# A change to a kernel

A Trainium2 kernel in raw Bass. Each change is traced through the code before it is run; then its result is given, and at the end why.

## The inputs

From the reference program:

~~~python
kernel_name = 'mk_lm_tower_d2_tok_ids768_r4_0ce7c9'
~~~

The reference program's inputs, by name, type and shape:

~~~text
x: int32 [4, 1024]
L0_tok_weight: float32 [192, 50257]
L0_attn_W_qkv: float32 [12, 16, 48]
L0_attn_b_qkv: float32 [12, 48]
L0_attn_W_out: float32 [192, 192]
L0_attn_b_out: float32 [192]
L0_ffn_router_w: float32 [192, 8]
L0_ffn_router_b: float32 [8]
L0_ffn_w1: float32 [8, 192, 512]
L0_ffn_w2: float32 [8, 192, 512]
L0_ffn_w3: float32 [8, 512, 192]
L1_attn_w_qkv: float32 [576, 192]
L1_attn_b_qkv: float32 [576]
L1_attn_w_proj: float32 [192, 192]
L1_attn_b_proj: float32 [192]
L1_attn_projection: float32 [64, 16]
L1_ffn_w_router: float32 [8, 192]
L1_ffn_expert_bias: float32 [8]
L1_ffn_Wg: float32 [8, 384, 192]
L1_ffn_Wu: float32 [8, 384, 192]
L1_ffn_Wd: float32 [8, 192, 384]
L1_ffn_sg: float32 [384, 192]
L1_ffn_su: float32 [384, 192]
L1_ffn_sd: float32 [192, 384]
~~~

## The kernel

This version passes the check below. Parts that the changes do not touch are left out, as marked.

~~~python
from contextlib import ExitStack, contextmanager
import numpy as np
import concourse.bass as bass
from concourse import mybir
F32 = mybir.dt.float32
BF16 = mybir.dt.bfloat16
I32 = mybir.dt.int32
U32 = mybir.dt.uint32
ALU = mybir.AluOpType
ACT = mybir.ActivationFunctionType
AX = mybir.AxisListType
P = 128
D = 192
DB = D - P
B, S = 4, 1024
T = B * S
NT = T // P
CT = 4
CHUNK = CT * P
TB = S // P
H, HD = 12, 16
# ... lines 22 to 36 left out
START = 1
# ... lines 38 to 76 left out
        last = nc.vector.bn_stats(stats[:, j, :], tile)
# ... lines 78 to 80 left out
        last = nc.vector.bn_aggr(mv[:, j, :], stats[:, j, :])
# ... lines 82 to 90 left out
        last = nc.vector.tensor_scalar(normed[:, j, :], tile, mv[:, j, 0:1], tmp[:, j:j + 1],
                                       ALU.subtract, ALU.mult)
# ... lines 93 to 108 left out
    main, rest, order = ((s.q_main, s.q_rest, Q_STACK), (s.k_main, s.k_rest, K_STACK))[which]
    for k, part in enumerate(order):
        stack, row = (main, odd * DB + k * HD) if k < MAIN else (rest, odd * DB + (k - MAIN) * HD)
# ... lines 112 to 121 left out
    cols = slice(u * CHUNK, (u + 1) * CHUNK)
    for r, (src, which, row) in enumerate(((slice(0, P), 0, 0), (slice(0, P), 1, 0),
                                           (slice(0, DB), 0, P), (slice(DB, P), 1, P))):
        n = src.stop - src.start
        dst = s.qk_parts[which, :, bass.ds(b * D + row, n), cols]
        sp.dma_start(dst.rearrange("c r t -> r c t"),
                     s.qk_split[src, u, min(r, 2), :, :]).then_inc(s.parts_sent[u], 16)
def embed_and_project(nc, a, s):
    with ExitStack() as ctx:
        new_sem = s.semaphores
        def sb(name, shape, dt=F32):
            return ctx.enter_context(nc.sbuf_tensor("ep_" + name, shape, dt))
        h, v_nat, ps = s.h, s.v_nat, s.psum
# ... lines 135 to 149 left out
        rest = sb("rest", [P, 2, 3, CHUNK])
        parts = s.qk_split
        m = sems(new_sem, "ep_ids ep_weights ep_ones ep_ident ep_qk_ps ep_v_left ep_link ep_pool_link ep_rest")
        two = {n: [new_sem(f"ep_{n}{u}") for u in range(2)] for n in
               ("var", "std", "xn", "xt_ps", "xt", "v_ps", "high", "middle")}
# ... lines 155 to 283 left out
        def _(pe):
# ... lines 285 to 298 left out
            for c in range(CHUNKS):
# ... lines 300 to 311 left out
                for half in range(2):
                    pe.wait_ge(m["ep_v_left"], START + 2 * c)
                    for j in range(2):
                        toks = slice((2 * half + j) * P, (2 * half + j + 1) * P)
# ... lines 316 to 319 left out
def softmax_attention(nc, a, s):
    with ExitStack() as ctx:
        new_sem = s.semaphores
        def sb(name, shape, dt=F32):
            return ctx.enter_context(nc.sbuf_tensor("sa_" + name, shape, dt))
        ps, v_nat, attn = s.psum, s.v_nat, s.attn
        HALF = 512
        SLOTS = 3
        OUT = 4 + SLOTS
        STEPS = 2 * TB
        W = 32
        IT = HALF // P
# ... lines 332 to 338 left out
        inv = sb("inv", [P, 2, IT, GH])
        turned = sb("turned", [P, 2, HALF])
# ... lines 341 to 343 left out
        max_dram = nc.dram_tensor("max_rows_dram", [NG, GH * TB, P], BF16, kind="Internal").ap()
# ... lines 345 to 348 left out
        ring_full = [new_sem(f"sa_ring_full{r}") for r in range(SLOTS)]
        ring_free = [new_sem(f"sa_ring_free{r}") for r in range(SLOTS)]
# ... lines 351 to 365 left out
        PAIRS = GH // 2 * TB
        ROWS = PAIRS + 2
        before = pairs_of(0, 0, PAIRS) + pairs_of(1, 0, 2) + ["rows"] + pairs_of(1, 2, AHEAD)
# ... lines 369 to 387 left out
        order = [u for n, st in steps for u in split_units(n, st)[:2] + tail_units(n, st) + split_units(n, st)[2:]]
# ... lines 389 to 394 left out
        def load_max(sp, g, b):
            sp.dma_start(max_dram[g], max_rows[:, g, :]).then_inc(max_stored[g], 16)
            sp.wait_ge(max_stored[g], START + 16 * (b + 1))
            rows = max_dram[g].rearrange("(o s u k) t -> u o s (k t)", o=1, u=2, k=TB)
            for odd in range(2):
                row = odd * DB + MAX_ROW
# ... lines 401 to 421 left out
        def _(pool):
# ... lines 423 to 427 left out
            for odd in range(2):
                row = odd * DB + MAX_ROW
# ... lines 430 to 452 left out
            def divide(n, half):
                b, g = divmod(n, NG)
                pool.wait_ge(inv_done, START + 2 * n + half + 1)
                heads = turned[:, half, :].rearrange("p (i s w) -> p i s w", s=GH, w=W)
                dst = attn[:, b * TB + half * IT:b * TB + (half + 1) * IT, g * GD:(g + 1) * GD]
                nc.gpsimd.tensor_tensor(dst.rearrange("p i (s d) -> p i s d", s=GH), heads[:, :, :, 0:HD],
                                        inv[:, half].unsqueeze(3).to_broadcast([P, IT, GH, HD]), ALU.mult
                                        ).then_inc(out_done, 1)
# ... lines 461 to 470 left out
        def _(dve):
# ... lines 472 to 482 left out
            def invert(n, half):
                dve.wait_ge(*taken(("out", n, half)))
                heads = turned[:, half, :].rearrange("p (i s w) -> p i s w", s=GH, w=W)
                nc.vector.reciprocal(inv[:, half], heads[:, :, :, HD]).then_inc(inv_done, 1)
# ... lines 487 to 516 left out
        def _(act):
# ... lines 518 to 526 left out
            def copy_out(n, half):
                act.wait_ge(pv_done[n % NG], START + STEPS * (n // NG) + TB * (half + 1))
                nc.scalar.copy(out_t[:, half, :], ps[:, OUT, :]).then_inc(out_copied[half], 1)
# ... lines 530 to 576 left out
        def _(pe):
            def scores(n, st, pair):
# ... lines 579 to 587 left out
                for odd in range(2):
                    rows = main_rows_of(odd)
                    nc.tensor.matmul(ps[:, 2 * pair + odd, :], k_main[rows, g, pair, keys], q_main[rows, g, pair, queries],
                                     start=True, stop=False)
                for odd in range(2):
                    rows = rest_rows_of(odd)
# ... lines 594 to 596 left out
            def produce(unit, r, k):
# ... lines 598 to 605 left out
                if kind == "max":
                    hd, qt, half = unit[2:]
                    rows = main_rows_of(hd % 2)
                    last = nc.tensor.matmul(ps[:, 4 + r, :], q_main[rows, g, hd // 2, qt * P:(qt + 1) * P],
                                            k_main[rows, g, hd // 2, half * 512:(half + 1) * 512], start=True, stop=True)
                elif kind == "rows":
                    heads = row_max[:, g].rearrange("p s t -> p (s t)")
# ... lines 613 to 632 left out
            def differences_of(i, n, p, qt):
# ... lines 634 to 643 left out
                for keys, first in ((k_main[:, n, p, 0:HALF], True), (k_neg[:, n, p, :], False)):
                    for odd in range(2):
                        rows = main_rows_of(odd)
# ... lines 647 to 651 left out
                for odd in range(2):
                    rows = main_rows_of(odd)
# ... lines 654 to 656 left out
            def turn_first_rows(i):
                pe.wait_ge(max_done[0], START + 1)
                pe.wait_ge(relus, START + sum(j <= i - 2 for j in joins))
                heads = row_max[:, 0].rearrange("p s t -> p (s t)")
# ... lines 661 to 680 left out
def close_attention(nc, a, s):
    with ExitStack() as ctx:
        new_sem = s.semaphores
        def sb(name, shape, dt=F32):
            return ctx.enter_context(nc.sbuf_tensor("ca_" + name, shape, dt))
        h, attn, ps = s.h, s.attn, s.psum
        RB = DB + 1
        wo_a, wo_b, wr_a, wr_b = s.wo_a, s.wo_b, s.wr_a, s.wr_b
        rows_ta = sb("rows_ta", [P, 2, CHUNK])
        rows_tb = sb("rows_tb", [DB + 1, 2, CHUNK])
# ... lines 691 to 704 left out
        W = s.COLS
        logits_t = sb("logits_t", [P, 2, P])
        def tiles_of(c, first=0, n=CT):
            return slice(c * CT + first, c * CT + first + n)
        def x2_cols(u, w, rows_of=slice(0, P), j=0, n=CHUNK):
# ... lines 710 to 723 left out
        def _(dve):
# ... lines 725 to 727 left out
            def copy_x2(c):
# ... lines 729 to 731 left out
                rows_of = slice(0, DB)
# ... lines 733 to 759 left out
        def _(act):
            def copy_rows(c):
                act.wait_ge(rows_ps, START + c + 1)
                if c >= 2:
                    act.wait_ge(out_ps, START + 2 * (c - 1))
                nc.scalar.copy(rows_ta[:, c % 2, :], ps[:, PS_A, :]).then_inc(rows_act, 1)
                nc.scalar.copy(rows_tb[0:DB, c % 2, :], ps[0:DB, PS_B, :]).then_inc(rows_act, 1)
# ... lines 767 to 789 left out
        def _(pe):
# ... lines 791 to 795 left out
            def transpose_rows(c):
                if c:
                    pe.wait_ge(rows_act, START + 2 * c)
                transposes(attn[:, tiles_of(c), :], PS_A, PS_B).then_inc(rows_ps, 1)
# ... lines 800 to 805 left out
            def project_out(c):
# ... lines 807 to 810 left out
                for half in range(2):
                    for j in range(2):
                        toks = slice((2 * half + j) * P, (2 * half + j + 1) * P)
# ... lines 814 to 850 left out
class SharedExpert:
# ... lines 852 to 864 left out
    def units(self, first, last):
# ... lines 866 to 872 left out
def up_loads(tiles, up_a, up_b):
    full, half = tiles
    return [(full[:, 0], up_a[:, 0]), (full[0:DB, 1], up_a[DB:P, 1]), (full[DB:P, 1], up_b[:, 1]),
            (half[DB:P], up_b[:, 0]), (half[0:DB], up_a[0:DB, 1])]
def shared_up(nc, pe, s, n):
    sh, ps = s.shared, s.psum
# ... lines 879 to 881 left out
    cols = slice(f * P, (f + 1) * P)
# ... lines 883 to 889 left out
    sh, ps = s.shared, s.psum
# ... lines 891 to 896 left out
        last = nc.tensor.matmul(ps[:, y + j // 2, j % 2 * D:(j % 2 + 1) * D], sh.g[:, n % 2, j * P:(j + 1) * P],
                                sh.down[:, f, :], start=(f == 0 and j % 2 == 0), stop=(f == sh.PARTS - 1),
                                skip_group_check=True)
    last.then_inc(sh.down_done, 1)
def shared_silu(nc, act, s, n):
    sh, ps = s.shared, s.psum
# ... lines 903 to 905 left out
def shared_product(nc, dve, s, n):
    sh, ps = s.shared, s.psum
    dve.wait_ge(sh.silu_done, START + n + 1)
    dve.wait_ge(sh.up_ps, START + n + 1)
    dve.wait_ge(sh.down_done, START + n - 1 if n else START)
    nc.vector.tensor_tensor(sh.g[:, n % 2, :], sh.silu[:, n % 2, :], ps[:, sh.banks(n)[1], :], ALU.mult
                            ).then_inc(sh.g_done, 1)
def shared_add(nc, dve, s, chunk):
    sh, ps = s.shared, s.psum
    y = sh.banks(chunk * sh.PARTS)[2]
    dve.wait_ge(sh.down_done, START + sh.PARTS * (chunk + 1))
    for half in range(2):
# ... lines 918 to 920 left out
def kept_y(s, chunk):
    first = NT * D // 2 + (chunk - SHARED_IN_CLOSE) * CT * D
    return s.attn[:].rearrange("p t d -> p (t d)")[:, first:first + CT * D]
def keep_y(nc, act, s, chunk):
    sh, ps = s.shared, s.psum
    y = sh.banks(chunk * sh.PARTS)[2]
    act.wait_ge(sh.down_done, START + sh.PARTS * (chunk + 1))
    for half in range(2):
# ... lines 929 to 938 left out
def route(nc, a, s, layer, k_top):
    with ExitStack() as ctx:
        new_sem = s.semaphores
        def sb(name, shape, dt=F32):
            return ctx.enter_context(nc.sbuf_tensor(f"ro{layer}_" + name, shape, dt))
# ... lines 944 to 946 left out
        ROWS = KT * P
        ps = s.psum
# ... lines 949 to 1187 left out
def experts(nc, a, s, layer, k_top, x_tokens, y_rows, out):
    with ExitStack() as ctx:
        new_sem = s.semaphores
        def sb(name, shape, dt=F32):
            return ctx.enter_context(nc.sbuf_tensor(f"ex{layer}_" + name, shape, dt))
        F = (F0, F1)[layer]
        FC = F // P
        PAIRS = blocks_of(k_top) // 2
        ROWS = k_top * T
        ps = s.psum
# ... lines 1198 to 1212 left out
        if layer == 1:
            BUFS = 4
            rows = s.attn[:].rearrange("p (b k j) d -> p b k j d", b=BUFS, k=k_top)
# ... lines 1216 to 1268 left out
        def _(sp):
            def load(c):
                if c >= BUFS:
                    sp.wait_ge(mixed, START + c - BUFS + 1)
                toks = y_rows[0:ROWS, :].rearrange("(k t p) d -> p k t d", p=P, t=NT)
# ... lines 1274 to 1411 left out
        def _(pe):
# ... lines 1413 to 1422 left out
            def transpose_x(k):
# ... lines 1424 to 1426 left out
                for u in range(2):
                    for v in range(2):
                        part = 2 * u + v
# ... lines 1430 to 1432 left out
            def half_rows(k):
                pe.wait_ge(xt_done, START + k + 1)
                pe.wait_ge(w_b_done, START + 2 * (k + 1))
                for u in blocks_in(k):
                    if not isinstance(k, int) or k > 0:
                        pe.wait_ge(g_done, START + 2 * (k - 1) + u + 1)
                    for c in range(FC):
                        cols = slice(c * P, (c + 1) * P)
# ... lines 1441 to 1490 left out
            with pe.Fori(1, PAIRS - 2) as k:
                step(k, True)
            step(PAIRS - 2, True)
            step(PAIRS - 1, False)
            if layer == 1:
                pe.wait_ge(g_done, START + 2 * PAIRS - 1)
                pe.wait_ge(y_done, y_taken(PAIRS - 1, 0))
                shared(behind)
def relu_attention_and_close(nc, a, s, y_rows):
    with ExitStack() as ctx:
        new_sem = s.semaphores
# ... lines 1502 to 1510 stand in the diff
        R = 32
# ... lines 1512 to 1517 stand in the diff
        half_bias = sb("half_bias", [P, 3])
        first_root = sb("first_root", [P, 1])
        stats = sb("stats", [P, 2, CT, 6])
        mv = sb("mv", [P, 2, CT, 2])
        var_eps = sb("var_eps", [P, 2, CT])
# ... lines 1523 to 1525 left out
        xt = sb("xt", [P, 2, 2, CHUNK])
        qk = sb("qk", [P, 2, 3, CHUNK])
        q_feat = sb("q_feat", [P, PAIRS, 2, CHUNK])
        k_feat = s.work[:, 0:H * CHUNK].rearrange("p (u n c) -> p u n c", u=2, n=PAIRS)
# ... lines 1530 to 1539 stand in the diff
        rows_tb = sb("rows_tb", [DB + 1, 2, CHUNK])
        x2 = s.x2
        W = s.COLS
        logits_t = sb("logits_t", [P, 2, P])
        stats2 = sb("stats2", [P, CT, 6])
# ... lines 1545 to 1549 left out
        ones_row, chain2, var2, std2_done, x2_done = (new_sem("rc_" + n) for n in (
            "ones", "chain", "var", "std", "x2"))
        weights, out_weights = s.relu_weights, s.out_weights
        (halved, zeroed, chain, mixed, var, ln_std, normed, xt_full, xt_done, accumulated, ctx_copied,
         context_ready) = (new_sem("ra_" + n) for n in (
             "halved", "zeroed", "chain", "mixed", "var", "std", "normed", "xt_full", "xt",
             "accumulated", "ctx_copied", "context_ready"))
        ring_full, ring_free = ([new_sem(f"ra_{n}{i}") for i in range(SLOTS)] for n in ("ring_full", "ring_free"))
        block = ctx.enter_context(nc.Block(no_gpsimd_drain=True))
# ... lines 1559 to 1565 stand in the diff
            order += [("kf", c, p) for p in range(PA)]
            if c and c % 2 == 0:
# ... lines 1568 to 1580 stand in the diff
        at, taken = {}, [0] * SLOTS
        for n, unit in enumerate(order + closing):
            slot = n % SLOTS if n < len(order) else (n - len(order)) % FEWER
            at[unit] = (slot, taken[slot])
            taken[slot] += 1
        def bank(unit):
            return at[unit][0]
        def full(unit):
            return ring_full[bank(unit)], START + at[unit][1] + 1
        def left(unit):
            return ring_free[bank(unit)], START + at[unit][1] + 1
        @block.sync
        def _(sp):
            def load_rows(c):
                if c >= 2:
                    sp.wait_ge(mixed, START + c - 1)
                sp.dma_start(rows[:, c % 2], y_rows[c * CHUNK:(c + 1) * CHUNK, :].rearrange("(t p) d -> p t d", p=P)
# ... lines 1598 to 1604 left out
            for c in range(CHUNKS):
                sp.wait_ge(x2_done, START + c + 1)
                sp.dma_start(tokens[:, c * CT:(c + 1) * CT, :], x2[:, c % 2]).then_inc(s.x_saved[c % 2], 16)
        WEIGHTS = 14 * 16
        @block.gpsimd
# ... lines 1610 to 1615 stand in the diff
            link = Chain(dve, chain)
            nc.vector.memset(rows_tb[DB:DB + 1, :, :], 1.0).then_inc(ones_row, 1)
            dve.wait_ge(weights, START + WEIGHTS)
            nc.vector.tensor_scalar(half_bias[:], bias[:], NORM, None, ALU.mult).then_inc(halved, 1)
            def close_experts(c):
                dve.wait_ge(landed[c % 2], START + 16 * (c // 2 + 1))
                for j in range(CT):
                    t = c * CT + j
                    last = nc.vector.scalar_tensor_tensor(h[:, t, :], rows[:, c % 2, j, :], s.gate[:, 0, t:t + 1],
                                                          h[:, t, :], ALU.mult, ALU.add)
# ... lines 1626 to 1641 left out
            def add_out(c):
                for i in range(2):
                    unit = ("po", c, i)
                    dve.wait_ge(*full(unit))
                    tiles = h[:, c * CT + 2 * i:c * CT + 2 * i + 2, :]
                    nc.vector.tensor_tensor(tiles, tiles, ps[:, bank(unit), 0:2 * D].rearrange("p (t d) -> p t d", d=D),
                                            ALU.add).then_inc(ring_free[bank(unit)], 1)
            def statistics2(c):
                for i in range(2):
                    dve.wait_ge(*left(("po", c, i)))
                layer_norm_stats(nc, dve, link2, tiles_of(c), stats2, mv2, var_eps2[:], var2)
            def normalise2(c):
                dve.wait_ge(std2_done, START + c + 1)
                if c >= 2:
                    dve.wait_ge(*full(("x2", c - 2, 1)))
                    dve.wait_ge(s.x_saved[c % 2], START + 16 * (c // 2))
                layer_norm_apply(nc, link2, tiles_of(c), x2[:, c % 2], mv2, var_eps2[:], std2[:], tmp2[:]
                                 ).then_inc(x2_done, 1)
            def features(unit, dst):
                dve.wait_ge(*full(unit))
                nc.vector.tensor_scalar(dst, ps[:, bank(unit), :], 0.0, KERNEL_EPS, ALU.max, ALU.add
                                        ).then_inc(ring_free[bank(unit)], 1)
            def read_context(b):
# ... lines 1665 to 1671 stand in the diff
                link(last)
                for lo, part, cols in halves:
                    heads = v_bias[part, :].rearrange("p (n l d) -> p n l d", l=HEADS, d=HD)[:, :, lo, :]
# ... lines 1675 to 1705 stand in the diff
                for p in range(PA):
                    features(("kf", c, p), k_feat[:, c % 2, p, :])
                if c and c % 2 == 0:
                    read_context(c // 2 - 1)
                if c + 2 < CHUNKS:
                    statistics(c + 2)
                if c >= 3:
                    statistics2(c - 3)
                for p in range(PA, PAIRS):
                    features(("kf", c, p), k_feat[:, c % 2, p, :])
# ... lines 1716 to 1736 stand in the diff
            add_out(C7)
            statistics2(C7)
            shared_product(nc, dve, s, 3)
            normalise2(C7)
            shared_product(nc, dve, s, 4)
            shared_product(nc, dve, s, 5)
            shared_add(nc, dve, s, 1)
        @block.scalar
        def _(act):
            nc.scalar.activation(first_root[:], s.ident[:, 0:1], ACT.Sqrt)
# ... lines 1747 to 1750 left out
            def copy_xt(c, w):
                act.wait_ge(xt_full, START + 2 * c + w + 1)
                nc.scalar.copy(xt[:, c % 2, w, :], ps[:, PS_X, :]).then_inc(xt_done, 1)
            def copy_qk(c):
                for r in range(3):
                    unit = ("qk", c, r)
                    act.wait_ge(*full(unit))
                    nc.scalar.activation(qk[:, c % 2, r, :], ps[:, bank(unit), :], ACT.Identity,
                                         bias=half_bias[:, r:r + 1], scale=NORM).then_inc(ring_free[bank(unit)], 1)
            def copy_v(c):
                for i in range(2):
                    unit = ("v", c, i)
                    act.wait_ge(*full(unit))
                    nc.scalar.copy(v[:, c % 2, i].rearrange("p n d -> p (n d)"), ps[:, bank(unit), 0:2 * D]
                                   ).then_inc(ring_free[bank(unit)], 1)
# ... lines 1766 to 1778 stand in the diff
                    act.wait_ge(*full(unit))
                    nc.scalar.copy(sh.xt[:, w, c * CHUNK:(c + 1) * CHUNK], ps[:, bank(unit), :]
                                   ).then_inc(ring_free[bank(unit)], 1)
            def take_logits(c):
                unit = ("lg", c, 0)
                act.wait_ge(*full(unit))
                if c >= 2:
                    act.wait_ge(*full(("lt", c - 2, 0)))
                nc.scalar.copy(logits_t[:, c % 2, :], ps[:, bank(unit), 0:P]).then_inc(ring_free[bank(unit)], 1)
            def copy_logits(c):
                unit = ("lt", c, 0)
                act.wait_ge(*full(unit))
                nc.scalar.copy(s.logits[:, c * CT:(c + 1) * CT, :],
                               ps[:, bank(unit), 0:P].rearrange("p (t w) -> p t w", w=W)[:, :, 0:E]
                               ).then_inc(ring_free[bank(unit)], 1)
# ... lines 1794 to 1802 left out
            for c in range(CHUNKS):
                if c + 1 < CHUNKS:
                    copy_qk(c + 1)
                if c + 2 < CHUNKS:
                    root(c + 2)
                if c >= 3:
# ... lines 1809 to 1822 stand in the diff
                    nc.scalar.copy(ctx_t[:].rearrange("p n c -> p (n c)"), ps[:, PS_C, 0:3 * P]).then_inc(ctx_copied, 1)
                if c + 2 < CHUNKS:
                    copy_xt(c + 2, 1)
                if c >= 3:
                    take_logits(c - 3)
            shared_silu(nc, act, s, 0)
# ... lines 1829 to 1840 stand in the diff
            root2(C7)
            shared_silu(nc, act, s, 4)
            take_logits(C6)
            copy_x2(C7)
            copy_logits(C6)
            shared_silu(nc, act, s, 5)
            take_logits(C7)
            copy_logits(C7)
        @block.tensor
        def _(pe):
            pe.wait_ge(weights, START + WEIGHTS)
            def claim(units):
                for unit in units:
                    pe.wait_ge(ring_free[bank(unit)], START + at[unit][1])
# ... lines 1855 to 1861 left out
            def project_qk(c):
                units = [("qk", c, r) for r in range(3)]
# ... lines 1864 to 1869 left out
                nc.tensor.matmul(dst[0], w_half[HIGH, 0, :], xt[HIGH, c % 2, 1, :], start=False, stop=True
                                 ).then_inc(ring_full[bank(units[0])], 1)
                nc.tensor.matmul(dst[1], w_half[LOW, 1, :], xt[LOW, c % 2, 0, :], start=False, stop=True
                                 ).then_inc(ring_full[bank(units[1])], 1)
                nc.tensor.matmul(dst[2], w_half[HIGH, 2, :], xt[HIGH, c % 2, 1, :], start=True, stop=False)
                nc.tensor.matmul(dst[2], w_full[:, 2, :], x[0], start=False, stop=True
                                 ).then_inc(ring_full[bank(units[2])], 1)
            def project_v(c):
                units = [("v", c, i) for i in range(2)]
                claim(units)
                even, odd = (ps[:, bank(unit), :] for unit in units)
                for n in range(2):
                    cols = slice(n * D, (n + 1) * D)
# ... lines 1883 to 1889 left out
                for unit, ins in zip(units, last):
                    ins.then_inc(ring_full[bank(unit)], 1)
            def of_pair(p, k):
                if p < PA:
                    rows_of = slice(p * R, (p + 1) * R)
                    return rows_of, feat_a[rows_of, p * P:(p + 1) * P], 1 if k else 0
                i = p - PA
                rows_of = slice(k * DB + i * R, k * DB + (i + 1) * R)
                return rows_of, feat_b[rows_of, k, i * P:(i + 1) * P], 2
            def q_features(c, pairs):
                claim([("qf", c, p) for p in pairs])
                for p in pairs:
                    rows_of, feat, r = of_pair(p, 0)
                    unit = ("qf", c, p)
                    nc.tensor.matmul(ps[:, bank(unit), :], feat, qk[rows_of, c % 2, r, :], start=True, stop=True
                                     ).then_inc(ring_full[bank(unit)], 1)
            def k_features(c, pairs):
                for r in range(3):
                    pe.wait_ge(*left(("qk", c, r)))
                claim([("kf", c, p) for p in pairs])
                for j in range(CT):
                    toks = slice(j * P, (j + 1) * P)
                    for p in pairs:
                        rows_of, feat, r = of_pair(p, 1)
                        unit = ("kf", c, p)
                        ins = nc.tensor.matmul(ps[:, bank(unit), toks], qk[rows_of, c % 2, r, toks], feat,
                                               start=True, stop=True)
                        if j == CT - 1:
                            ins.then_inc(ring_full[bank(unit)], 1)
            def accumulate(c):
                b, u = divmod(c, 2)
                for i in range(2):
                    pe.wait_ge(*left(("v", c, i)))
# ... lines 1923 to 1929 stand in the diff
                    first, final = u == 0 and j == 0, u == 1 and j == CT - 1
                    toks = slice(j * P, (j + 1) * P)
                    value = v[:, u, j % 2, j // 2, :]
                    for n in range(2 * PAIRS):
                        i, group = n % 4, n // 4
                        p, w = (n, value[:, n * R:(n + 1) * R]) if n < PAIRS else (n - PAIRS, ones_v[:])
                        last = nc.tensor.matmul(ps[i * R:(i + 1) * R, PS_C, group * P:(group + 1) * P], w,
                                                k_feat[:, u, p, toks], start=first and group == 0, stop=final,
# ... lines 1938 to 1940 left out
            def turn_context(b):
                unit = ("ct", b, 0)
                pe.wait_ge(ctx_copied, START + b + 1)
                claim([unit])
                for n in range(3):
                    last = nc.tensor.transpose(ps[:, bank(unit), n * P:(n + 1) * P], ctx_t[:, n, :], s.ident[:])
                last.then_inc(ring_full[bank(unit)], 1)
            def outputs(c):
                b, u = divmod(c, 2)
# ... lines 1950 to 1966 stand in the diff
                    for unit, part in zip(units, cols):
                        ins = nc.tensor.transpose(ps[0:part.stop - part.start, bank(unit), j * P:(j + 1) * P],
# ... lines 1969 to 1979 stand in the diff
            def project_out(c):
# ... lines 1981 to 1988 stand in the diff
                    for j in range(2):
                        toks = slice((2 * i + j) * P, (2 * i + j + 1) * P)
                        dst = ps[:, bank(unit), j * D:(j + 1) * D]
                        nc.tensor.matmul(dst, rows_ta[:, c % 2, toks], wo_a[:], start=True, stop=False)
                        last = nc.tensor.matmul(dst, rows_tb[:, c % 2, toks], wo_b[:], start=False, stop=True)
                    last.then_inc(ring_full[bank(unit)], 1)
            def compute_logits(c):
                for w in range(2):
                    pe.wait_ge(*left(("x2", c, w)))
                unit = ("lg", c, 0)
                claim([unit])
                for w, rows_of, router in ((0, slice(0, P), wr_a), (1, HIGH, wr_b)):
                    for j in range(CT):
                        toks = slice(c * CHUNK + j * P, c * CHUNK + (j + 1) * P)
                        last = nc.tensor.matmul(ps[j * W:(j + 1) * W, bank(unit), 0:P], router[rows_of],
                                                sh.xt[rows_of, w, toks], start=(w == 0), stop=(w == 1))
                last.then_inc(ring_full[bank(unit)], 1)
            def turn_logits(c):
                pe.wait_ge(*left(("lg", c, 0)))
                unit = ("lt", c, 0)
                claim([unit])
                nc.tensor.transpose(ps[:, bank(unit), 0:P], logits_t[:, c % 2, :], s.ident[:]
                                    ).then_inc(ring_full[bank(unit)], 1)
# ... lines 2012 to 2017 left out
            for c in range(CHUNKS):
# ... lines 2019 to 2023 left out
                k_features(c, range(PA, PAIRS))
# ... lines 2025 to 2028 left out
                q_features(c, range(PA))
                if c + 1 < CHUNKS:
                    project_v(c + 1)
                if c + 2 < CHUNKS:
                    transpose(c + 2, 0)
                q_features(c, range(PA, PAIRS))
# ... lines 2035 to 2041 stand in the diff
                if c >= 2:
                    project_out(c - 2)
                if c >= 3:
                    compute_logits(c - 3)
            pe.wait_ge(sh.loaded, START + 16 * sh.LOADS)
# ... lines 2047 to 2049 left out
            turn_context(B - 1)
            turn_logits(C5 - 1)
            transpose_x2(C5)
            outputs(C6)
            for slot in range(FEWER, SLOTS):
# ... lines 2055 to 2068 stand in the diff
            transpose_x2(C6)
            shared_down(nc, pe, s, 3)
            shared_up(nc, pe, s, 4)
            compute_logits(C6)
            transpose_x2(C7)
            shared_down(nc, pe, s, 4)
            turn_logits(C6)
            shared_up(nc, pe, s, 5)
            compute_logits(C7)
            shared_down(nc, pe, s, 5)
            turn_logits(C7)
class Stores:
    PA = 4
    COLS = 32
    def relu_tiles(self, sb):
        pairs = H // 2
# ... lines 2085 to 2141 left out
def expert_weights(nc, a, s, layer):
    up_a, up_b, down = (a[f"e{layer}_{n}"] for n in ("up_a", "up_b", "down"))
    F = up_a.shape[3]
    with ExitStack() as ctx:
        def sb(name, shape):
            return ctx.enter_context(nc.sbuf_tensor(f"w_e{layer}_{name}", shape, F32))
# ... lines 2148 to 2154 left out
def tower(nc, a, out):
    with ExitStack() as ctx:
        def sb(name, shape, dt=F32):
            return ctx.enter_context(nc.sbuf_tensor(name, shape, dt))
# ... lines 2159 to 2161 left out
        s.psum = ctx.enter_context(nc.psum_tensor("psum", [P, 8, 512], F32))
        s.h = sb("h", [P, NT, D])
        s.attn = sb("attn", [P, NT, D])
        s.ident = sb("ident", [P, P])
# ... lines 2166 to 2180 left out
        for n, started in enumerate(lasting + sem.waiting):
# ... lines 2182 to 2187 left out
        with (nc.sbuf_tensor("v_nat", [P, NT, D], F32) as s.v_nat,
              nc.sbuf_tensor("q_main", [P, NG, GH // 2, S], BF16) as s.q_main,
              nc.sbuf_tensor("q_rest", [P, NG, GH // 2, S], BF16) as s.q_rest,
              nc.sbuf_tensor("k_main", [P, NG, GH // 2, S], BF16) as s.k_main,
              nc.sbuf_tensor("k_rest", [P, NG, GH // 2, S], BF16) as s.k_rest,
              nc.sbuf_tensor("qk_split", [P, 2, 3, PARTS, CHUNK], BF16) as s.qk_split):
# ... lines 2194 to 2204 left out
        with ExitStack() as layer:
            def shared_sb(name, shape):
                return layer.enter_context(nc.sbuf_tensor("sh_" + name, shape, F32))
# ... lines 2208 to 2215 left out
            s.x2 = layer.enter_context(nc.sbuf_tensor("x2_1", [P, 2, CT, D], F32))
# ... lines 2217 to 2226 left out
def _layouts(x, L0_tok_weight, L0_attn_W_qkv, L0_attn_b_qkv, L0_attn_W_out, L0_attn_b_out, L0_ffn_router_w,
# ... lines 2228 to 2231 left out
    def rows_of(w, n):
        full = np.zeros((n * P, w.shape[-1]), f)
# ... lines 2234 to 2236 left out
    for hd in range(H):
        at = slice(hd * HD, (hd + 1) * HD)
# ... lines 2239 to 2290 left out
~~~

## The check

Each version is built for the chip and then run in the instruction-level simulator with its race detector on. The run must end, and the outputs must be finite and agree with the reference within bounds. A version can fail by a data race, a semaphore race, a deadlock, NaN or inf, wrong values, a read of memory that it has not written, or a refusal by the build. The simulator fills memory that was never written with NaN and refuses most reads of bytes that still belong to an earlier tile.

## Change 1, to the kernel above

~~~diff
--- before.py
+++ after.py
@@ -1502,9 +1502,6 @@
         def sb(name, shape, dt=F32):
             return ctx.enter_context(nc.sbuf_tensor("ra_" + name, shape, dt))
         h, attn, ps, sh = s.h, s.attn, s.psum, s.shared
-        V1 = HD + 1
-        HH = H // 2
-        PH = 3
         HEADS = 2
         PAIRS = H // HEADS
         PA = 4
@@ -1512,6 +1509,7 @@
         NORM = float(HD) ** -0.25
         SLOTS = 6
         PS_X, PS_C = 6, 7
+        ZEROED = 4
         LOW, HIGH = slice(0, DB), slice(DB, P)
         w_full, w_half, wv_full, wv_half = s.w_full, s.w_half, s.wv_full, s.wv_half
         v_bias, bias, feat_a, feat_b = s.v_bias, s.relu_bias, s.feat_a, s.feat_b
@@ -1530,10 +1528,13 @@
         v = sb("v", [P, 2, 2, 2, D])
         ones_v = sb("ones_v", [P, R])
         ctx_t = sb("ctx_t", [P, 3, P])
-        context = sb("context", [P, 2, PH, HH * V1])
+        context = sb("context", [P, PAIRS, R])
+        sums = sb("sums", [P, PAIRS * R])
+        spread = sb("spread", [P, D])
         k_sums = sb("k_sums", [P, PAIRS, HD])
         biased = sb("biased", [P, PAIRS, HD])
-        inv = sb("inv", [P, 2, 2, H])
+        inv = sb("inv", [P, P])
+        turned = attn[:].rearrange("p t d -> p (t d)")[:, 0:4 * CHUNK].rearrange("p (u n c) -> p u n c", u=2, c=CHUNK)
         rows = sb("rows", [P, 2, CT, D], BF16)
         wo_a, wo_b, wr_a, wr_b = s.wo_a, s.wo_b, s.wr_a, s.wr_b
         rows_ta = sb("rows_ta", [P, 2, CHUNK])
@@ -1559,7 +1560,8 @@
         def front(c):
             return [("qk", c, r) for r in range(3)], [("v", c, i) for i in range(2)]
         def close_units(c, names):
-            return [(n, c, i) for n in names for i in range(1 if n in ("lg", "lt") else 2)] if c >= 0 else []
+            count = {"lg": 1, "lt": 1, "x2": 2, "po": 2, "out": 3, "iv": CT}
+            return [(n, c, i) for n in names for i in range(count[n])] if c >= 0 else []
         order = sum(front(0), [])
         for c in range(CHUNKS):
             qk_units, v_units = front(c + 1) if c + 1 < CHUNKS else ([], [])
@@ -1568,13 +1570,13 @@
                 order.append(("ct", c // 2 - 1, 0))
             order += qk_units + [("kf", c, p) for p in range(PA, PAIRS)] + close_units(c - 4, ["lt"])
             if c >= 2:
-                order += [("out", c - 2, i) for i in range(2)]
+                order += close_units(c - 2, ["out"])
             order += [("qf", c, p) for p in range(PA)] + v_units + [("qf", c, p) for p in range(PA, PAIRS)]
-            order += close_units(c - 3, ["x2"]) + close_units(c - 2, ["rows"]) + close_units(c - 2, ["po"]) + close_units(c - 3, ["lg"])
+            order += close_units(c - 3, ["x2"]) + close_units(c - 2, ["iv", "po"]) + close_units(c - 3, ["lg"])
         C5, C6, C7 = range(CHUNKS - 3, CHUNKS)
         closing = [("ct", B - 1, 0)]
-        for names, c in ((["lt"], C5 - 1), (["x2"], C5), (["out"], C6), (["out"], C7), (["rows"], C6), (["lg"], C5),
-                         (["po"], C6), (["lt"], C5), (["rows"], C7), (["po"], C7), (["x2"], C6), (["lg"], C6),
+        for names, c in ((["lt"], C5 - 1), (["x2"], C5), (["out", "iv"], C6), (["out"], C7), (["lg"], C5),
+                         (["po"], C6), (["lt"], C5), (["iv"], C7), (["po"], C7), (["x2"], C6), (["lg"], C6),
                          (["x2"], C7), (["lt"], C6), (["lg"], C7), (["lt"], C7)):
             closing += close_units(c, names)
         FEWER = 4
@@ -1610,6 +1612,8 @@
         def _(pool):
             s.semaphores.clear_past()
             nc.gpsimd.memset(context[:], 0.0).then_inc(zeroed, 1)
+            nc.gpsimd.memset(sums[:], 0.0).then_inc(zeroed, 1)
+            nc.gpsimd.memset(spread[:], 0.0).then_inc(zeroed, 1)
             nc.gpsimd.memset(ones_v[:], 1.0).then_inc(zeroed, 1)
         @block.vector
         def _(dve):
@@ -1665,7 +1669,7 @@
                 unit = ("ct", b, 0)
                 got = ps[:, bank(unit), 0:3 * P].rearrange("p (w n r) -> p w n r", w=2, r=R)
                 dve.wait_ge(*full(unit))
-                dve.wait_ge(zeroed, START + 2)
+                dve.wait_ge(zeroed, START + ZEROED)
                 halves = [(lo, slice(lo * M_FEAT, (lo + 1) * M_FEAT), slice(lo * HD, (lo + 1) * HD)) for lo in range(HEADS)]
                 for lo, part, cols in halves:
                     last = nc.vector.tensor_copy(k_sums[part], got[part, 1, :, cols])
@@ -1675,31 +1679,39 @@
                     last = nc.vector.tensor_tensor(biased[part], k_sums[part], heads, ALU.mult)
                 link(last)
                 for lo, part, cols in halves:
-                    for p in range(PH):
-                        at = (HEADS * p + lo) * V1
-                        nc.vector.tensor_copy(context[part, :, p, at + HD:at + V1], k_sums[part, p::PH, 0:1])
-                        last = nc.vector.tensor_tensor(context[part, :, p, at:at + HD], got[part, 0, p::PH, cols],
-                                                       biased[part, p::PH, :], ALU.add)
+                    for first, pairs in ((0, PAIRS), (H, PAIRS), (2 * H, PA)):
+                        places = slice(first + lo, first + lo + (pairs - 1) * (R + HEADS) + 1, R + HEADS)
+                        nc.vector.tensor_copy(sums[part, places], k_sums[part, 0:pairs, 0])
+                    last = nc.vector.tensor_tensor(context[part, :, cols], got[part, 0, :, cols], biased[part], ALU.add)
                 last.then_inc(context_ready, 1)
                 dve.wait_ge(context_ready, START + b + 1)
                 dve.nop(nofuse=True).then_inc(ring_free[bank(unit)], 1)
+            def invert(c):
+                unit = ("out", c, 2)
+                dve.wait_ge(*full(unit))
+                nc.vector.reciprocal(inv[:], ps[:, bank(unit), 0:P]).then_inc(ring_free[bank(unit)], 1)
             def divide(c):
+                u = c % 2
                 for i in range(2):
-                    unit = ("out", c, i)
-                    heads = ps[:, bank(unit), 0:2 * H * V1].rearrange("p (t h v) -> p t h v", t=2, v=V1)
+                    dve.wait_ge(*left(("out", c, i)))
+                if c >= 2:
+                    dve.wait_ge(*full(("po", c - 2, 1)))
+                for j in range(CT):
+                    unit = ("iv", c, j)
+                    toks = slice(j * P, (j + 1) * P)
                     dve.wait_ge(*full(unit))
-                    if c:
-                        dve.wait_ge(*left(("out", c - 1, i)))
-                    if c >= 2:
-                        dve.wait_ge(*full(("rows", c - 2, 0)))
-                        dve.wait_ge(*full(("rows", c - 2, 1)))
-                    link(nc.vector.reciprocal(inv[:, i], heads[:, :, :, HD]))
-                    dst = attn[:, c % 2 * CT + 2 * i:c % 2 * CT + 2 * i + 2, :].rearrange("p t (h d) -> p t h d", d=HD)
-                    nc.vector.tensor_tensor(dst, heads[:, :, :, 0:HD], inv[:, i].unsqueeze(3).to_broadcast(
-                        [P, 2, H, HD]), ALU.mult).then_inc(ring_free[bank(unit)], 1)
+                    nc.vector.tensor_tensor(rows_ta[:, u, toks], turned[:, u, 0, toks], ps[:, bank(unit), 0:P], ALU.mult)
+                    nc.vector.tensor_tensor(rows_tb[0:DB, u, toks], turned[0:DB, u, 1, toks], ps[0:DB, bank(unit), P:2 * P],
+                                            ALU.mult).then_inc(ring_free[bank(unit)], 1)
             for c in range(2):
                 statistics(c)
                 normalise(c)
+            dve.wait_ge(zeroed, START + ZEROED)
+            for j in range(CT):
+                part = slice(j * R, (j + 1) * R)
+                last = nc.vector.tensor_copy(spread[part, :].rearrange("p (h d) -> p h d", d=HD),
+                                             s.ident[part, j * R:j * R + H].unsqueeze(2).to_broadcast([R, H, HD]))
+            link(last)
             for c in range(CHUNKS):
                 if c >= 3:
                     add_out(c - 3)
@@ -1716,21 +1728,25 @@
                 if c + 2 < CHUNKS:
                     normalise(c + 2)
                 if c >= 2:
-                    divide(c - 2)
+                    invert(c - 2)
                 if c >= 3:
                     normalise2(c - 3)
                 for p in range(PAIRS):
                     features(("qf", c, p), q_feat[:, p, c % 2, :])
+                if c >= 2:
+                    divide(c - 2)
             add_out(C5)
             statistics2(C5)
             read_context(B - 1)
             normalise2(C5)
             shared_product(nc, dve, s, 0)
+            invert(C6)
+            shared_product(nc, dve, s, 1)
             divide(C6)
-            shared_product(nc, dve, s, 1)
-            divide(C7)
+            invert(C7)
             add_out(C6)
             statistics2(C6)
+            divide(C7)
             shared_product(nc, dve, s, 2)
             normalise2(C6)
             shared_add(nc, dve, s, 0)
@@ -1766,13 +1782,17 @@
             def root2(c):
                 act.wait_ge(var2, START + c + 1)
                 nc.scalar.activation(std2[:], var_eps2[:], ACT.Sqrt).then_inc(std2_done, 1)
-            def copy_rows(c):
+            def copy_out(c):
+                most, rest = (("out", c, i) for i in range(2))
                 if c >= 2:
-                    act.wait_ge(*full(("po", c - 2, 1)))
-                for i, dst in enumerate((rows_ta[:, c % 2, :], rows_tb[0:DB, c % 2, :])):
-                    unit = ("rows", c, i)
-                    act.wait_ge(*full(unit))
-                    nc.scalar.copy(dst, ps[0:(P, DB)[i], bank(unit), :]).then_inc(ring_free[bank(unit)], 1)
+                    for j in range(CT):
+                        act.wait_ge(*left(("iv", c - 2, j)))
+                act.wait_ge(*full(most))
+                nc.scalar.copy(turned[:, c % 2, 0, :], ps[:, bank(most), :]).then_inc(ring_free[bank(most)], 1)
+                act.wait_ge(*full(rest))
+                nc.scalar.copy(turned[0:DB, c % 2, 1, 0:CHUNK // 2], ps[0:DB, bank(rest), 0:CHUNK // 2])
+                nc.scalar.copy(turned[0:DB, c % 2, 1, CHUNK // 2:], ps[DB:P, bank(rest), 0:CHUNK // 2]
+                               ).then_inc(ring_free[bank(rest)], 1)
             def copy_x2(c):
                 for w in range(2):
                     unit = ("x2", c, w)
@@ -1809,14 +1829,14 @@
                     root2(c - 3)
                 if c >= 4:
                     copy_logits(c - 4)
+                if c >= 2:
+                    copy_out(c - 2)
                 if c + 1 < CHUNKS:
                     copy_v(c + 1)
                 if c + 2 < CHUNKS:
                     copy_xt(c + 2, 0)
                 if c >= 3:
                     copy_x2(c - 3)
-                if c >= 2:
-                    copy_rows(c - 2)
                 if c % 2:
                     b = c // 2
                     act.wait_ge(accumulated, START + b + 1)
@@ -1829,12 +1849,12 @@
             copy_logits(C5 - 1)
             root2(C5)
             copy_x2(C5)
+            copy_out(C6)
             shared_silu(nc, act, s, 1)
-            copy_rows(C6)
+            copy_out(C7)
             take_logits(C5)
             shared_silu(nc, act, s, 2)
             copy_logits(C5)
-            copy_rows(C7)
             root2(C6)
             shared_silu(nc, act, s, 3)
             copy_x2(C6)
@@ -1923,7 +1943,7 @@
                 for p in range(PAIRS):
                     pe.wait_ge(*left(("kf", c, p)))
                 if c == 0:
-                    pe.wait_ge(zeroed, START + 2)
+                    pe.wait_ge(zeroed, START + ZEROED)
                 if u == 0:
                     pe.wait_ge(ctx_copied, START + b)
                 for j in range(CT):
@@ -1950,17 +1970,24 @@
                 pe.wait_ge(context_ready, START + b + 1)
                 for p in range(PAIRS):
                     pe.wait_ge(*left(("qf", c, p)))
-                for i in range(2):
-                    unit = ("out", c, i)
-                    claim([unit])
-                    for j in range(2):
-                        toks = slice((2 * i + j) * P, (2 * i + j + 1) * P)
-                        for p in range(PAIRS):
-                            half, n = divmod(p, PH)
-                            at = (2 * j + half) * HH * V1
-                            last = nc.tensor.matmul(ps[:, bank(unit), at:at + HH * V1], q_feat[:, p, u, toks],
-                                                    context[:, half, n, :], start=(n == 0), stop=(n == PH - 1))
-                    last.then_inc(ring_full[bank(unit)], 1)
+                units = close_units(c, ["out"])
+                claim(units)
+                most, rest, denominators = (ps[:, bank(unit), :] for unit in units)
+                for p in range(PA):
+                    last = nc.tensor.matmul(most[p * R:(p + 1) * R, :], context[:, p, :], q_feat[:, p, u, :],
+                                            start=True, stop=True)
+                last.then_inc(ring_full[bank(units[0])], 1)
+                for half in range(2):
+                    for i in range(PAIRS - PA):
+                        row, toks = half * DB + i * R, slice(half * CHUNK // 2, (half + 1) * CHUNK // 2)
+                        last = nc.tensor.matmul(rest[row:row + R, 0:CHUNK // 2], context[:, PA + i, :],
+                                                q_feat[:, PA + i, u, toks], start=True, stop=True)
+                last.then_inc(ring_full[bank(units[1])], 1)
+                for p in range(PAIRS):
+                    for j in range(CT):
+                        last = nc.tensor.matmul(denominators[j * R:(j + 1) * R, 0:P], sums[:, p * R:(p + 1) * R],
+                                                q_feat[:, p, u, j * P:(j + 1) * P], start=(p == 0), stop=(p == PAIRS - 1))
+                last.then_inc(ring_full[bank(units[2])], 1)
             def transpose_tiles(src, units, cols):
                 claim(units)
                 for j in range(CT):
@@ -1969,11 +1996,17 @@
                                                   src[:, j, part], s.ident[:])
                         if j == CT - 1:
                             ins.then_inc(ring_full[bank(unit)], 1)
-            def transpose_rows(c):
-                for i in range(2):
-                    pe.wait_ge(*left(("out", c, i)))
-                transpose_tiles(attn[:, c % 2 * CT:(c % 2 + 1) * CT, :], close_units(c, ["rows"]),
-                                (slice(0, P), slice(P, D)))
+            def spread_inverse(c):
+                pe.wait_ge(*left(("out", c, 2)))
+                units = close_units(c, ["iv"])
+                claim(units)
+                for cols, at in ((slice(0, P), slice(0, P)), (slice(P, D), slice(P, 2 * P))):
+                    for j, unit in enumerate(units):
+                        rows_of = slice(j * R, (j + 1) * R)
+                        ins = nc.tensor.matmul(ps[0:cols.stop - cols.start, bank(unit), at], spread[rows_of, cols],
+                                               inv[rows_of, :], start=True, stop=True)
+                        if at.start:
+                            ins.then_inc(ring_full[bank(unit)], 1)
             def transpose_x2(c):
                 pe.wait_ge(x2_done, START + c + 1)
                 transpose_tiles(x2[:, c % 2], close_units(c, ["x2"]), (slice(0, P), slice(DB, D)))
@@ -1981,8 +2014,8 @@
                 if c == 0:
                     pe.wait_ge(out_weights, START + 128)
                     pe.wait_ge(ones_row, START + 1)
-                for i in range(2):
-                    pe.wait_ge(*left(("rows", c, i)))
+                for j in range(CT):
+                    pe.wait_ge(*left(("iv", c, j)))
                 for i in range(2):
                     unit = ("po", c, i)
                     claim([unit])
@@ -2035,7 +2068,7 @@
                 if c >= 3:
                     transpose_x2(c - 3)
                 if c >= 2:
-                    transpose_rows(c - 2)
+                    spread_inverse(c - 2)
                 accumulate(c)
                 if c + 2 < CHUNKS:
                     transpose(c + 2, 1)
@@ -2055,14 +2088,14 @@
                 pe.wait_ge(ring_free[slot], START + taken[slot])
             shared_down(nc, pe, s, 0)
             shared_up(nc, pe, s, 1)
+            spread_inverse(C6)
             outputs(C7)
-            transpose_rows(C6)
             compute_logits(C5)
             shared_down(nc, pe, s, 1)
             shared_up(nc, pe, s, 2)
             project_out(C6)
             turn_logits(C5)
-            transpose_rows(C7)
+            spread_inverse(C7)
             shared_down(nc, pe, s, 2)
             shared_up(nc, pe, s, 3)
             project_out(C7)
~~~

### Trace

1. Hunks in order.
- Constants: `V1`, `HH`, `PH` removed; `ZEROED = 4` added.
- Tiles: `context` becomes [P,6,32]; `sums` [P,192] and `spread` [P,192] are new; `inv` becomes [P,128]; `turned` is a view of `attn` columns 0..2047.
- Ring order: "out" has 3 units, "iv" has 4, "rows" is gone; `order` and `closing` are rewritten.
- Pool: four memsets increment `zeroed`.
- DVE: `read_context` fills `sums`; `invert` is new; `divide` writes `rows_ta`/`rows_tb`; `spread` is filled; calls move.
- ACT: `copy_rows` becomes `copy_out`, with new places.
- PE: `outputs` is transposed, `spread_inverse` replaces `transpose_rows`, and `project_out` waits on iv.

2. Names and space. The new `at` in `spread_inverse` is local; `claim`, `bank` and `left` read the outer dictionary from their own scopes. The tiles go from 612+48 floats to 192+192+192+128, which is 176 bytes more per partition. The unprinted total cannot be formed.

3. `turned` over `attn`. Two u halves of 1024 floats end at 2048. `kept_y` starts at `NT * D // 2` = 3072 for the first kept chunk, so the printed alias does not meet it.

4. `zeroed`. Four increments come from Pool, and both DVE and PE wait for `START + ZEROED`. DVE waits before writing `spread` and before `sums`/`context`, so no memset can land late.

5. Is `sums` indexed correctly? Pair p, half lo should go to column 32p + head, with head = 2p+lo. `places` steps `R + HEADS` = 34: p=0 gives lo, p=3 gives 102+lo = 96+6+lo, p=5 gives 170+lo = 160+10+lo. The second copy at 12 fills heads again in columns 12..23. The third covers 24..31 with four pairs (heads 0..7) and ends at 24+1+102 = 127. All 32 denominator rows are therefore real sums, and the reciprocal meets no zero row. The largest index is 12+1+170 = 183, within 192.

6. `context[part, :, cols]` takes 16 columns per lo; the off blocks keep the zero memset. Output row 32p+16lo+d is the feature (2p+lo)*16+d, the order `wo_a` had from the old transpose. Pairs 4 and 5 go to `rest` rows half*64+i*32, 256 tokens each. `copy_out` puts partitions 0..63 into columns 0..255 and 64..127 into 256..511. Every byte of `turned[0:DB, u, 1]` read by `divide` is written.

7. PSUM groups. `most` and `rest` have one start/stop matmul per quadrant. `denominators` interleaves four groups, j in quadrant j, with p outer. The Trainium skill's PSUM page says `first_mm` clears a bank only on the quadrants written, so the groups do not clear each other. In `spread_inverse` two row-group-j matmuls write bank j at columns 0..127 and 128..255. The second start clears bits of a finished group, not data. Could different row tiles meet in one bank? Each j has its own unit, and four consecutive units land in distinct slots modulo 6 or modulo 4, so within one `spread_inverse` call no two row tiles share a bank.

8. `spread`: `s.ident[part, j*R:j*R+H]` broadcast over 16 gives 1 where row = head; rows 12..31 read zeros off the diagonal. Product row f is thus inv of head f//16. PE's first read follows `left(("out", c, 2))`, incremented by a DVE `invert` issued after `link(last)`. Operands start at partition 32j on both sides, as the old `q_features` slices do.

9. Can `invert(c)` overwrite `inv` under PE? `divide(c-1)` comes first in DVE order and waits `full(("iv", c-1, j))` for all j, each incremented on the second use of `inv`. In the tail, `divide(C6)` precedes `invert(C7)`. Protected.

10. Waits removed with old `divide`: its full on out protected `q_feat` and `context`. Now `invert` waits on unit 2, incremented by the last matmul of `outputs`, and PE matmuls complete in program order. It stands before `features(("qf"...` and before the next `read_context`. For b=3, `invert(5)` in loop 7 precedes `read_context(B - 1)`. Both tiles stay covered.

11. `rows_ta[u]` reuse: `divide` waits `full(("po", c - 2, 1))`. `turned[u]` reuse: `copy_out` waits all four `left(("iv", c - 2, j))`, each after both DVE reads. DVE's read of `turned` waits `left` of out 0 and 1, the latter on the second ACT copy. PE's `project_out` waits for all four iv releases, after both row writes.

12. Ring in the loop. At a middle c with lt: o0..o2 replace qk0..2 (ACT `copy_qk`, earlier). qf0..3 replace kf4, kf5, lt, o0; v replaces o1, o2; qf4, qf5 replace qf0, qf1. x2 replaces qf2, qf3; iv replaces v0, v1, qf4, qf5; po replaces x2; lg replaces iv0. `copy_out` now precedes `copy_v`, and `invert` precedes the qf features, so o0..o2 are freed in time. `divide` follows the qf features that free iv's slots. First trip c=2: o0 replaces ct, freed by `read_context(0)`; iv replaces qf2, qf3, v0, v1. Last trip c=7: iv replaces qf2..5. No cycle in these trips. Lines 2025 to 2028, where `outputs` is called, are left out.

13. Tail on four slots: ct 0, lt 1, x2 2,3, out6 0,1,2, iv6 3,0,1,2, out7 3,0,1, lg5 2, po6 3,0, lt5 1, iv7 2,3,0,1, po7 2,3. PE calls follow that order. `outputs(C7)` needs iv6 0..2 freed: `divide(C6)`, after product 1, after silu 1, after `copy_out(C6)`; all their inputs precede on PE. `project_out(C6)` needs out7 0,1 from `copy_out(C7)`, right after silu 1. `turn_logits(C5)` needs out7 2 from `invert(C7)`. `spread_inverse(C7)` needs po6 from `add_out(C6)`, which stands before `divide(C7)`, and lt5 from `copy_logits(C5)` after silu 2, whose up is already issued. `shared_down(2)` needs product 2, after `divide(C7)`, whose iv7 PE issued earlier. The chain runs to the end.

14. Operand rules: each `tensor_tensor` in `divide` has one PSUM input; `reciprocal` reads one PSUM bank. The ACT copy from partitions 64..127 to 0..63 keeps 64 lanes from aligned starts. The Trainium skill states no bar on a start shift there, and its Vector page's held model allows differing start quadrants, though it speaks for another engine.

15. Weighing: no fault is found. The riskiest new access is single-buffered `inv`, closed by `divide` waiting `full(("iv", c, j))` before the next `invert`; next is the four-slot tail, traced without a cycle. A pass is the forecast, the residual risk lying in left-out call order and unprinted space.

Verdict before the run: it passes the check (chance of passing: 83 in 100).

### Result

The version passed the check. It also gave the right result on a Trainium2 chip.

## Why change 1 passed

A near version failed with a data race:

~~~text
RaceCondition: Serialization hazard (Pool instruction with Q7 core 2 writing SBUF partitions 32-47 then Pool instruction with Q7 core 0 writing SBUF partitions 32-47): the earlier instruction is Pool instruction #197 and engine Pool is only synchronized with Pool instructions through #196 when the current instruction issues; two Q7 cores both reading, or both writing, the same 16 SBUF partitions at the same time can corrupt data and hang the Pool engine (seen on trn2 hardware). Make the Pool engine wait for the earlier instruction's completion before it issues the current one.
Earlier instruction:
[cut]
~~~

From that version to this one:

~~~diff
--- before.py
+++ after.py
@@ -1510,5 +1510,5 @@
         SLOTS = 6
         PS_X, PS_C = 6, 7
-        ZEROED = 4 + CT
+        ZEROED = 4
         LOW, HIGH = slice(0, DB), slice(DB, P)
         w_full, w_half, wv_full, wv_half = s.w_full, s.w_half, s.wv_full, s.wv_half
@@ -1616,10 +1616,4 @@
             nc.gpsimd.memset(spread[:], 0.0).then_inc(zeroed, 1)
             nc.gpsimd.memset(ones_v[:], 1.0).then_inc(zeroed, 1)
-            pool.wait_ge(zeroed, START + 3)
-            for j in range(CT):
-                part = slice(j * R, (j + 1) * R)
-                nc.gpsimd.tensor_copy(spread[part, :].rearrange("p (h d) -> p h d", d=HD),
-                                      s.ident[part, j * R:j * R + H].unsqueeze(2).to_broadcast([R, H, HD])
-                                      ).then_inc(zeroed, 1)
         @block.vector
         def _(dve):
@@ -1713,4 +1707,10 @@
                 statistics(c)
                 normalise(c)
+            dve.wait_ge(zeroed, START + ZEROED)
+            for j in range(CT):
+                part = slice(j * R, (j + 1) * R)
+                last = nc.vector.tensor_copy(spread[part, :].rearrange("p (h d) -> p h d", d=HD),
+                                             s.ident[part, j * R:j * R + H].unsqueeze(2).to_broadcast([R, H, HD]))
+            link(last)
             for c in range(CHUNKS):
                 if c >= 3:
~~~

The easiest place to break is the fill of `spread`. Its four copies start at partitions 0, 32, 64 and 96. The four Pool memsets start at partition 0.

The near version made the copies on Pool after `pool.wait_ge(zeroed, START + 3)`, although four memsets increment `zeroed`. That wait left `nc.gpsimd.memset(ones_v[:], 1.0)` open, likely the message's #197, with #196 likely the `spread` memset. From a start of 0, core 2 writes partitions 32-47. In the copy with j = 1 the operand starts at 32, so core 0 writes them. Different tiles do not help: the message's rule is about two cores on the same 16 partitions, not about shared bytes. The copy with j = 0 keeps the memsets' core map, which is why the named range is 32-47.

This version runs the copies on the Vector engine after `dve.wait_ge(zeroed, START + ZEROED)`, with `ZEROED = 4` equal to the four increments. Pool keeps only memsets from partition 0, each core on its own partitions. `link(last)` stands before the loop, and PE's first read of `spread` waits `left(("out", c, 2))`, incremented by `invert`.

The trace in hindsight. The forecast was right. Step 4 checked the wait ahead of the fill of `spread`: four increments, and the Vector engine waits for all four. Step 8 then carries `spread` to its PE read. The trace never asked which Q7 cores serve each Pool operand, so the near fault's rule went unnamed; step 15 rated single-buffered `inv` as the main risk. Recounted, 704 floats against 660 give 176 bytes, the largest `sums` index is 183, and the ring and tail slots agree. Step 13 leaves out lg5, whose slot iv7 also reuses; `take_logits(C5)` frees it. The pass settles step 14's start shift and step 12's unprinted call of `outputs`. Step 2's space total rested on left-out lines.

To carry over. When fills on partition slices are added to Pool after full-tile memsets, count the cores from each operand's start partition and check that a wait or an explicit drain covers every earlier Pool instruction in which another core writes the same 16 partitions (or reads them, where the fill reads them too), even one that writes another tile.
